# A change to a kernel

A Trainium2 kernel in raw Bass. Each change is traced through the code before it is run; then its result is given, and at the end why.

## The inputs

From the reference program:

~~~python
kernel_name = 'mk_adaln_d1_jaxref_r4_8b40f5'
~~~

The reference program's inputs, by name, type and shape:

~~~text
L0_attn_x: float32 [4, 1024, 256]
L0_attn_Wq: float32 [256, 256]
L0_attn_bq: float32 [256]
L0_attn_Wk: float32 [256, 256]
L0_attn_bk: float32 [256]
L0_attn_Wv: float32 [256, 256]
L0_attn_bv: float32 [256]
L0_ffn_gate_w: float32 [256, 8]
L0_ffn_dense_1_w: float32 [8, 1024, 256]
L0_ffn_dense_1_b: float32 [8, 1024]
L0_ffn_dense_2_w: float32 [8, 256, 512]
L0_ffn_dense_2_b: float32 [8, 256]
L0_c: float32 [4, 256]
L0_wmod: float32 [256, 1536]
~~~

## The kernel

This version passes the check below. Parts that the changes do not touch are left out, as marked.

~~~python
import math
from contextlib import ExitStack
import numpy as np
import concourse.bass as bass
from concourse import mybir
ALU = mybir.AluOpType
ACT = mybir.ActivationFunctionType
F32 = mybir.dt.float32
BF16 = mybir.dt.bfloat16
FP16 = mybir.dt.float16
I32 = mybir.dt.int32
U32 = mybir.dt.uint32
AX_X = mybir.AxisListType.X
P = 128
BATCH, SEQ, D = 4, 1024, 256
TOKENS = BATCH * SEQ
KD = D // P
EXPERTS, HID = 8, 512
KF = HID // P
TOP_K = 2
BLK = 512
NBLK = TOKENS // BLK
TPB = BLK // P
# ... lines 24 to 30 stand in the diff
SX, SW, SH = 8.0, 64.0, 16.0
SUP = SX * SW
GLU_TOP = LIMIT / (1.0 + math.exp(-ALPHA * LIMIT))
QUAD = MOE_TILES // 4
TE = 4 * (QUAD + 2)
HI, LO = 0, 1
SPLIT = ((HI, HI), (LO, HI), (HI, LO))
WCH = 1024
# ... lines 39 to 51 left out
def adaln_moe_kernel(nc, x, wqkv, bqkv, gate_w, w1, b1, w2, b2, c_t, wmod, dft, idft, ident, tri, iota, out):
# ... lines 53 to 55 left out
    h_scratch = nc.dram_tensor("h_scratch", (TOKENS, 2 * D), FP16).ap()
    y_scratch = nc.dram_tensor("y_scratch", (PAIRS, D), F32).ap()
# ... lines 58 to 62 left out
    with ExitStack() as ctx:
        def sb(name, shape, dt=F32):
            return ctx.enter_context(nc.sbuf_tensor(name, shape, dt))
        def sem(name):
            return ctx.enter_context(nc.semaphore(name))
        def sems(name, n):
            return [sem(f"{name}{i}") for i in range(n)]
        w1_sb = sb("w1_sb", [P, 2, EXPERTS * KD * 2 * HID], FP16)
        w_stage = sb("w_stage", [P, 2, WCH])
        ident_sb = sb("ident_sb", [P, P])
        ident_h = sb("ident_h", [P, P], FP16)
# ... lines 74 to 76 left out
        region = sb("region", [P, REGION])
        cursor = [0]
        def carve(n):
            cursor[0] += n
            assert cursor[0] <= REGION, cursor
            return region[:, cursor[0] - n:cursor[0]]
# ... lines 83 to 101 left out
        NF = 2 * P + 1
# ... lines 103 to 128 left out
        c_sig = rec[:, 32:32 + KD * BATCH].rearrange("p (k b) -> p k b", k=KD)
        c_silu = rec[:, 48:48 + KD * BATCH].rearrange("p (k b) -> p k b", k=KD)
        gate_sb = rec[:, 64:64 + KD * EXPERTS].rearrange("p (k e) -> p k e", k=KD)
        cursor[0] = 0
# ... lines 133 to 146 stand in the diff
        x2_lo = cursor[0]
        GRP = 8
        d_x = carve(TILES * D).rearrange("p (t j d) -> p t j d", t=NBLK, j=TPB)
        cursor[0] = x2_lo
        best = carve(TILES * 8).rearrange("p (t e) -> p t e", e=8)
        best_i = carve(TILES * 8).bitcast(U32).rearrange("p (t e) -> p t e", e=8)
        pick = carve(PCOLS)
        onehot = carve(PCOLS * EXPERTS).rearrange("p (c e) -> p c e", e=EXPERTS)
        onehot_b = carve(PCOLS * EXPERTS // 2).bitcast(BF16)
        rank = carve(PCOLS * EXPERTS)
        tot = carve(PCOLS * EXPERTS).rearrange("p (c e) -> p c e", e=EXPERTS)
        cum = carve(EXPERTS * (PCOLS + 1)).rearrange("p (e c) -> p e c", e=EXPERTS)
        small = carve(16 * EXPERTS).rearrange("p (a e) -> p a e", e=EXPERTS)
        slot = carve(PCOLS)
        slot_i = carve(2 * PCOLS).bitcast(I32).rearrange("p (a c) -> p a c", a=2)
        slot_hl = carve(2 * PCOLS).rearrange("p (a c) -> p a c", a=2)
# ... lines 163 to 172 stand in the diff
        iota_all = carve(P + 1)
        iota_sb = iota_all[:, 0:P]
        pcol = iota_all[:, P:P + 1]
        cursor[0] = 0
        d_y = carve(NBLK * TOP_K * TPB * D).rearrange("p (t k j d) -> p t k j d", t=NBLK, k=TOP_K, j=TPB)
        ps = ctx.enter_context(nc.psum_tensor("ps", [P, 8, 512], F32))
        TP, OUT, ROT0 = 0, 2, 4
        def rot(item):
            return ps[:, ROT0 + place[item] % ROT, :]
# ... lines 182 to 199 left out
            sem(n) for n in "route cast_done rank_mm w_exp hi_made perm_mm tiles_ready w_sub".split())
        w_in = sems("w_in", 2)
        iota_in = sem("iota_in")
        w_scaled, w_hi, w_lo, gate_split, h2_hi, h2_lo, hid_hi, x2_in = (sem(n) for n in (
# ... lines 204 to 212 stand in the diff
        block = ctx.enter_context(nc.Block())
        def bank_free(e, item):
            n = place[item] - ROT
            if n >= 0:
# ... lines 217 to 220 left out
        W1_CHUNKS = EXPERTS * KD * 2 * HID // WCH
        W_CHUNKS = W1_CHUNKS + EXPERTS * KF * D // WCH
        def load_weights(sp, n):
# ... lines 224 to 228 left out
            sp.dma_start(w_stage[:, n % 2, :], src).then_inc(w_in[n % 2], 16)
# ... lines 230 to 234 left out
        def _(sp):
# ... lines 236 to 264 left out
            for e in range(EXPERTS):
                if 2 * NBLK + 2 + e < W_CHUNKS:
                    load_weights(sp, 2 * NBLK + 2 + e)
            sp.dma_start(b1_t.rearrange("p e a q -> p (e a q)"), b1).then_inc(bias_in, 16)
# ... lines 269 to 279 stand in the diff
            for t in range(NBLK):
                sp.wait_ge(d_ready, t + 1)
                sp.dma_start(out_blk[t], d_x[:, t]).then_inc(d_out, 16)
            sp.wait_ge(d_out, 16 * NBLK)
        @block.tensor
        def _(pe):
            def transform_weights():
                pe.wait_ge(const_in, 128)
                pe.wait_ge(wraw_in, 16)
                for c in range(3):
                    for kd in range(KD):
                        for ke in range(KD):
                            mm = pe.matmul(ps[:, c * KD + kd, 0:NF], wraw[:, c, ke, kd * P:(kd + 1) * P],
                                           dft_sb[:, ke, :], start=(ke == 0), stop=(ke == KD - 1))
                        mm.then_inc(pe_setup, 1)
                for r in range(3):
                    for ke in range(KD):
                        lhs = dft_sb[:, ke, r * P:(r + 1) * P] if r < 2 else alt_rep
                        mm = pe.matmul(ps[:, 6, 3 * r:3 * r + 3], lhs, bq_sb[:, ke, :],
                                       start=(ke == 0), stop=(ke == KD - 1))
                mm.then_inc(pe_setup, 1)
                pe.wait_ge(wmod_in, 16)
                pe.wait_ge(silu_done, 1)
                for w in range(2):
                    for kd in range(KD):
                        for ke in range(KD):
                            at = w * D + kd * P
                            mm = pe.matmul(ps[:, 7, (w * KD + kd) * BATCH:(w * KD + kd + 1) * BATCH],
                                           wmod_sb[:, ke, at:at + P], c_silu[:, ke, :],
                                           start=(ke == 0), stop=(ke == KD - 1))
                mm.then_inc(pe_setup, 1)
            def broadcast_modulation():
                pe.wait_ge(rep_done, 1)
                for b in range(BATCH):
                    for half in range(2):
                        n = 2 * b + half
                        pe.wait_ge(act_setup, n + 1)
                        for ke in range(KD):
                            mm = pe.matmul(ps[:, n, :], silu_rep[:, ke, b, :],
                                           wmod_sb[:, ke, (2 + 2 * half) * D:(4 + 2 * half) * D],
                                           start=(ke == 0), stop=(ke == KD - 1))
                        mm.then_inc(mod_mm, 1)
                pe.wait_ge(mod_copied, 2 * BATCH)
            def transpose_rows(src, t, done):
                for k in range(KD):
                    for j in range(TPB):
                        mm = pe.transpose(ps[:, TP + k, j * P:(j + 1) * P], src[:, j, k * P:(k + 1) * P],
                                          ident_sb[:])
                    mm.then_inc(done, 1)
            def project(t):
# ... lines 330 to 336 left out
                for i in range(6):
                    c, r = i // 2, i % 2
                    bank_free(pe, ("z", t, i))
                    for k in range(KD):
                        mm = pe.matmul(rot(("z", t, i)), w_spec[:, c, k, r * P:(r + 1) * P], h_t[:, k, :],
# ... lines 342 to 344 left out
                for j in range(TPB):
                    for k in range(KD):
                        mm = pe.matmul(rot(("ny", t, 0))[:, 3 * j:3 * j + 3], h_t[:, k, j * P:(j + 1) * P],
# ... lines 348 to 355 left out
            def gate_rows(t):
                pe.wait_ge(h2_lo, t + 1)
                pe.wait_ge(ht_ready, KD * min(t + 4, NBLK))
                for k in range(KD):
                    bank = ps[:, TP + k, :].bitcast(FP16)
                    for a in (HI, LO):
                        for j in range(TPB):
                            mm = pe.transpose(bank[:, a * BLK + j * P:a * BLK + (j + 1) * P],
                                              h2_parts[:, j, a, k * P:(k + 1) * P], ident_h[:])
                    mm.then_inc(tp2_done, 1)
            def gate(t):
                pe.wait_ge(h2t_ready, KD * (t + 1))
                bank_free(pe, ("gate", t, 0))
                for j in range(TPB):
                    n = 0
                    for k in range(KD):
                        cols = h_t[:, k, :].bitcast(FP16)
                        for xa, wa in SPLIT:
                            mm = pe.matmul(rot(("gate", t, 0))[:, j * EXPERTS:(j + 1) * EXPERTS],
# ... lines 375 to 377 left out
                mm.then_inc(gate_mm, 1)
            def nyquist_row(t):
                pe.wait_ge(ny_done, t + 1)
                bank_free(pe, ("row", t, 0))
                for j in range(TPB):
                    mm = pe.transpose(rot(("row", t, 0))[0:1, j * P:(j + 1) * P], ny_g[:, j:j + 1], ident_sb[:])
                mm.then_inc(row_mm, 1)
            def inverse(t):
# ... lines 386 to 390 left out
                for j in range(TPB):
                    for r in range(2):
                        mm = pe.matmul(ps[:, OUT + j // 2, (j % 2) * D:(j % 2 + 1) * D],
                                       prod[:, 0, r, j * P:(j + 1) * P], idft_ga[:, (t // 2) % 2, r, :],
                                       start=(r == 0), stop=(r == 1))
                mm.then_inc(idft_done, 1)
# ... lines 397 to 409 left out
                    inverse(t)
            pe.wait_ge(cast_done, 1)
            pe.matmul(ps[:, 0, :], tri_b[:, 0, :], onehot_b, start=True, stop=True)
            pe.matmul(ps[:, 1, :], tri_b[:, 1, :], onehot_b, start=True, stop=True).then_inc(rank_mm, 1)
# ... lines 414 to 485 stand in the diff
            nc.scalar.activation(c_sig, c_sb, ACT.Sigmoid).then_inc(sig_done, 1)
            for n in range(6):
                act.wait_ge(pe_setup, n + 1)
                nc.scalar.activation(w_spec[:, n // KD, n % KD, :], ps[:, n, 0:NF], ACT.Copy).then_inc(act_setup, 1)
            act.wait_ge(pe_setup, 7)
            nc.scalar.activation(bias_f, ps[:, 6, 0:9], ACT.Copy).then_inc(act_setup, 1)
            act.wait_ge(pe_setup, 8)
            nc.scalar.activation(sca_t.rearrange("p w k b -> p (w k b)"), ps[:, 7, 0:4 * BATCH],
                                 ACT.Copy).then_inc(act_setup, 1)
            for b in range(BATCH):
                act.wait_ge(mod_mm, 2 * b + 1)
                nc.scalar.activation(mod_bc[:, b, 0:2, :], ps[:, 2 * b, :].rearrange("p (m d) -> p m d", m=2),
                                     ACT.Copy).then_inc(mod_copied, 1)
                act.wait_ge(mod_mm, 2 * b + 2)
                nc.scalar.activation(mod_bc[:, b, 2, :], ps[:, 2 * b + 1, 0:D], ACT.Copy)
                nc.scalar.activation(gb_bc[:, b, :], ps[:, 2 * b + 1, D:2 * D], ACT.Copy).then_inc(mod_copied, 1)
# ... lines 502 to 504 left out
            def spectra(t):
# ... lines 506 to 508 left out
                for k in range(KD):
# ... lines 510 to 514 left out
                    nc.scalar.activation(h_t[:, k, :], ps[:, TP + k, :], ACT.Identity,
                                         bias=sca_t[:, 0, k, b:b + 1],
                                         scale=sca_t[:, 1, k, b:b + 1]).then_inc(ht_ready, 1)
            def evacuate(t):
# ... lines 519 to 521 left out
                for i in range(6):
                    c, r = i // 2, i % 2
                    act.wait_ge(z_mm, 6 * t + i + 1)
                    nc.scalar.activation(z[:, t % 2, c, r, :], rot(("z", t, i)), ACT.Identity,
                                         bias=bias_f[:, 3 * r + c:3 * r + c + 1]).then_inc(z_ready, 1)
# ... lines 527 to 538 left out
            def gate_rows(t):
                for k in range(KD):
# ... lines 541 to 543 left out
                    nc.scalar.activation(h_t[:, k, :].bitcast(FP16), ps[:, TP + k, :].bitcast(FP16),
                                         ACT.Copy).then_inc(h2t_ready, 1)
            def gate(t):
                act.wait_ge(gate_mm, t + 1)
                nc.scalar.activation(gates[:, t * TPB:(t + 1) * TPB, :],
                                     rot(("gate", t, 0))[:, 0:TPB * EXPERTS].rearrange("p (j e) -> p j e", j=TPB),
                                     ACT.Copy, scale=1.0 / (SX * SW)).then_inc(gate_ready, 1)
            def split_rows(t):
# ... lines 552 to 555 left out
                nc.scalar.activation(h2_parts[:, :, HI, :], x2, ACT.Copy).then_inc(h2_hi, 1)
            def split_weights(n):
                act.wait_ge(w_in[n % 2], 16 * (n // 2 + 1))
                nc.scalar.activation(w_stage[:, n % 2, :], w_stage[:, n % 2, :], ACT.Copy,
                                     scale=SW).then_inc(w_scaled, 1)
                act.wait_ge(w_scaled, n + 1)
                nc.scalar.activation(parts_of(n)[HI], w_stage[:, n % 2, :], ACT.Copy).then_inc(w_hi, 1)
            def nyquist_row(t):
                act.wait_ge(row_mm, t + 1)
                act.wait_ge(g_ready, 2 * (t + 1))
                nc.scalar.activation(prod[0:1, 0, IM, :], rot(("row", t, 0))[0:1, :], ACT.Copy).then_inc(row_ready, 1)
# ... lines 567 to 591 left out
            for n in range(2 * NBLK, W_CHUNKS):
                split_weights(n)
            act.wait_ge(w_sub, 1)
            nc.scalar.activation(pw_tmp[:, 1, :], pw_tmp[:, 0, :], ACT.Exp).then_inc(w_exp, 1)
# ... lines 596 to 643 stand in the diff
                    nc.scalar.activation(d_y[:, t, 0, j, :], d_y[:, t, 0, j, :], ACT.Copy,
                                         scale=pair_w[:, 0, t * TPB + j:t * TPB + j + 1]).then_inc(d_w1, 1)
        @block.vector
        def _(dve):
            V = nc.vector
            dve.wait_ge(sig_done, 1)
            V.tensor_tensor(c_silu, c_sb, c_sig, ALU.mult).then_inc(silu_done, 1)
            dve.wait_ge(silu_done, 1)
            V.tensor_copy(silu_rep, c_silu.unsqueeze(3).to_broadcast([P, KD, BATCH, P])).then_inc(rep_done, 1)
            V.tensor_copy(ident_h[:], ident_sb[:]).then_inc(gate_split, 1)
            V.tensor_scalar(gate_sb, gate_sb, SW, None, ALU.mult).then_inc(gate_split, 1)
            dve.wait_ge(gate_split, 2)
            V.tensor_copy(gate_h[:, HI], gate_sb).then_inc(gate_split, 1)
            dve.wait_ge(gate_split, 3)
            V.tensor_tensor(gate_h[:, LO], gate_sb, gate_h[:, HI], ALU.subtract).then_inc(gate_split, 1)
            dve.wait_ge(act_setup, 8)
            V.tensor_scalar(sca_t[:, 1], sca_t[:, 1], 1.0, None, ALU.add).then_inc(mod_ready, 1)
            def clamp_gain(g, n):
                V.tensor_scalar(mod_tmp, g, 0.0, 2.0, ALU.is_ge, ALU.mult).then_inc(mod_ready, 1)
# ... lines 663 to 668 left out
                V.scalar_tensor_tensor(out=g, in0=mod_tmp, scalar=-1.0, in1=g, op0=ALU.add,
                                       op1=ALU.mult).then_inc(mod_ready, 1)
                dve.wait_ge(mod_ready, n + 4)
            def modulation():
# ... lines 673 to 675 left out
                V.tensor_scalar(mod_bc[:, :, 2, :], mod_bc[:, :, 2, :], 1.0, SX, ALU.add, ALU.mult).then_inc(mod_ready, 1)
                V.tensor_scalar(mod_bc[:, :, 1, :], mod_bc[:, :, 1, :], SX, None, ALU.mult).then_inc(mod_ready, 1)
            def moments(src, w, t, s_stats, s_agg, s_var, mvt, sd):
# ... lines 679 to 684 left out
                V.tensor_scalar(sd, mvt[:, :, 1], EPS_LN, None, ALU.add).then_inc(s_var, 1)
# ... lines 686 to 688 left out
            def ln1_rows(t):
# ... lines 690 to 694 left out
                for j in range(TPB):
                    V.tensor_scalar(n_sb[:, j, :], x_sb[:, t % XS, j, :], mv1[:, t % 2, j, 0:1],
                                    rstd[:, t % 2, j:j + 1], ALU.subtract, ALU.mult).then_inc(n_ready, 1)
# ... lines 698 to 772 left out
            def ln2_rows(t):
# ... lines 774 to 781 left out
                for j in range(TPB):
                    dve.wait_ge(h2_mid, TPB * t + j + 1)
                    V.scalar_tensor_tensor(out=x2[:, j, :], in0=x2[:, j, :], scalar=rstd[:, 2, j:j + 1],
                                           in1=mod_bc[:, b, 1, :], op0=ALU.mult, op1=ALU.add).then_inc(h2_ready, 1)
# ... lines 786 to 809 left out
            def step(ins):
                steps[0] += 1
                ins.then_inc(route, 1)
                dve.wait_ge(route, steps[0])
# ... lines 814 to 818 left out
            for t in range(TILES):
                ins = V.max(best[:, t, :], gates[:, t, :])
            step(ins)
            for t in range(TILES):
                ins = V.max_index(best_i[:, t, :], best[:, t, :], gates[:, t, :])
# ... lines 824 to 829 left out
            step(V.tensor_scalar(strict_f, iota_sb, pcol, None, ALU.is_gt))
            step(V.tensor_copy(tri_b[:, 0, :], strict_f))
            step(V.memset(tri_b[:, 1, :], 1.0))
            V.tensor_copy(onehot_b, onehot.rearrange("p c e -> p (c e)")).then_inc(cast_done, 1)
            dve.wait_ge(rank_mm, 1)
            step(V.tensor_copy(rank, ps[:, 0, :]))
            step(V.tensor_copy(tot.rearrange("p c e -> p (c e)"), ps[:, 1, :]))
            step(V.memset(cum[:, :, 0:1], 0.0))
            for e in range(EXPERTS):
# ... lines 839 to 851 stand in the diff
                                 ALU.add))
            step(V.tensor_tensor(rank_v, rank_v, onehot, ALU.mult))
            step(V.tensor_reduce(slot, rank_v, AX_X, ALU.add))
            step(V.tensor_copy(slot_i[:, 0, :], slot))
            step(V.tensor_scalar(slot_i[:, 1, :], slot_i[:, 0, :], 7, None, ALU.logical_shift_right))
            step(V.tensor_copy(slot_hl[:, 1, :], slot_i[:, 1, :]))
            step(V.scalar_tensor_tensor(out=slot_hl[:, 0, :], in0=slot_hl[:, 1, :], scalar=-float(P), in1=slot,
                                        op0=ALU.mult, op1=ALU.add))
            step(V.tensor_scalar(small[:, 6, 0:1], pcol, 1.0, None, ALU.add))
            step(V.tensor_scalar(pair_no, iota_sb[:, 0:PCOLS], float(P), None, ALU.mult))
            step(V.tensor_scalar(pair_no, pair_no, small[:, 6, 0:1], None, ALU.add))
            for c in range(PCOLS):
                g = c // GRP % 2
                if c % GRP == 0:
                    if c >= 2 * GRP:
# ... lines 867 to 873 stand in the diff
            step(V.tensor_reduce(tile_e, te_cmp, AX_X, ALU.add))
# ... lines 875 to 891 stand in the diff
            step(V.tensor_scalar(perm[:, 2, :], perm[:, 0, :], float(TOKENS + 1), -float(TOKENS), ALU.is_ge, ALU.mult))
            step(V.scalar_tensor_tensor(out=perm[:, 1, :], in0=perm[:, 0, :], scalar=-1.0, in1=perm[:, 2, :],
                                        op0=ALU.add, op1=ALU.add))
            V.tensor_scalar(gather_idx, perm[:, 1, :], 0.0, None, ALU.max).then_inc(tiles_ready, 1)
            dve.wait_ge(tiles_ready, 4)
            dve.wait_ge(bias_in, 16 * 2)
# ... lines 898 to 948 stand in the diff
                    dve.wait_ge(d_w1, n + 1)
                    V.scalar_tensor_tensor(out=d_y[:, t, 0, j, :], in0=d_y[:, t, 1, j, :],
                                           scalar=pair_w[:, 1, n:n + 1], in1=d_y[:, t, 0, j, :],
                                           op0=ALU.mult, op1=ALU.add).then_inc(d_w2, 1)
                dve.wait_ge(d_w2, TPB * (t + 1))
                V.tensor_tensor(d_y[:, t, 0], d_y[:, t, 0], gb_bc[:, t // 2, :].unsqueeze(1).to_broadcast([P, TPB, D]),
                                ALU.mult).then_inc(d_gb, 1)
# ... lines 956 to 958 left out
                V.tensor_tensor(d_x[:, t], d_y[:, t, 0], d_x[:, t], ALU.add).then_inc(d_ready, 1)
        @block.gpsimd
        def _(pool):
            G = nc.gpsimd
            def low_weights(n):
                pool.wait_ge(w_hi, n + 1)
                hi, lo = parts_of(n)
                G.tensor_tensor(lo, w_stage[:, n % 2, :], hi, ALU.subtract).then_inc(w_lo, 1)
            def magnitudes(t):
                pool.wait_ge(sq_ready, 3 * (t + 1))
                G.tensor_tensor(mag[:, t % 2], sq[:, :, RE, :], sq[:, :, IM, :], ALU.add).then_inc(mag_ready, 1)
            def low_rows(t):
                pool.wait_ge(h2_hi, t + 1)
                G.tensor_tensor(h2_parts[:, :, LO, :], x2, h2_parts[:, :, HI, :], ALU.subtract).then_inc(h2_lo, 1)
            magnitudes(0)
            pool.wait_ge(mod_ready, 11)
            for t in range(NBLK):
                s, b = t % 2, t // 2
                if s == 0:
                    if b >= 2:
                        pool.wait_ge(idft_done, 2 * (b - 1))
                    for r in range(2):
                        ins = G.tensor_tensor(idft_ga[:, b % 2, r, :], idft_sb[:, r, :], mod_bc[:, b, 0, :], ALU.mult)
                    ins.then_inc(ga_ready, 1)
                pool.wait_ge(rq_ready, t + 1)
                for r in range(2):
                    ins = G.tensor_tensor(z[:, s, QRY, r, :], z[:, s, QRY, r, :], mag[:, s, QRY, :], ALU.mult)
                ins.then_inc(uq_ready, 1)
                pool.wait_ge(uq_ready, t + 1)
                pool.wait_ge(scan_ready, 2 * (t + 1))
                for a in range(2):
                    for r in range(2):
                        ins = G.tensor_tensor(prod[:, a, r, :], s_run[:, s, a, :], z[:, s, QRY, r, :], ALU.mult)
                    ins.then_inc(x1_ready, 1)
# ... lines 993 to 998 left out
            low_rows(NBLK - 1)
            for n in range(2 * NBLK, W_CHUNKS):
                low_weights(n)
# ... lines 1002 to 1017 stand in the diff
            for t in range(MOE_TILES):
                scatter(t)
                if t + LEAD < MOE_TILES:
                    gather(t + LEAD)
def constants():
    f32 = np.float32
    e, k = np.arange(D), np.arange(P)
    turn = 2.0 * np.pi * ((e[:, None] * k[None, :]) % D) / D
# ... lines 1026 to 1071 left out
~~~

## The check

Each version is built for the chip and then run in the instruction-level simulator with its race detector on. The run must end, and the outputs must be finite and agree with the reference within bounds. A version can fail by a data race, a semaphore race, a deadlock, NaN or inf, wrong values, a read of memory that it has not written, or a refusal by the build. The simulator fills memory that was never written with NaN and refuses most reads of bytes that still belong to an earlier tile.

## Change 1, to the kernel above

~~~diff
--- before.py
+++ after.py
@@ -24,7 +24,10 @@
 TILES = TOKENS // P
 PAIRS = TOKENS * TOP_K
 PCOLS = PAIRS // P
-MOE_TILES = PAIRS // P + EXPERTS - 1
+SUB = 2
+MT = SUB * P
+MOE_TILES = PAIRS // MT + EXPERTS - 1
+SLOT_COLS = SUB * MOE_TILES
 EPS_UNIT, EPS_LN = 1e-8, 1e-5
 ALPHA, LIMIT = 1.702, 9.0
 KEY, VAL, QRY = 0, 1, 2
@@ -133,14 +136,14 @@
         w2_sb = carve(EXPERTS * KF * D).bitcast(FP16).rearrange("p (a n) -> p a n", a=2)
         b1_t = carve(EXPERTS * 2 * KF).rearrange("p (e a q) -> p e a q", e=EXPERTS, a=2)
         b2_bc = carve(EXPERTS * D)
-        xg = carve(4 * D).bitcast(FP16).rearrange("p (s d) -> p s d", s=4)
-        xg_t = carve(2 * D).bitcast(FP16).rearrange("p (s n) -> p s n", s=2)
-        gs = carve(2 * HID).rearrange("p (s n) -> p s n", s=2)
-        vv = carve(2 * HID).rearrange("p (s n) -> p s n", s=2)
-        hid = carve(4 * HID).bitcast(FP16).rearrange("p (s a n) -> p s a n", s=4, a=2)
-        y_sb = w_stage[:, 1, 0:2 * D].rearrange("p (s d) -> p s d", s=2)
-        gather_idx = carve(MOE_TILES).bitcast(I32)
-        scatter_idx = carve(MOE_TILES).bitcast(I32)
+        xg = carve(4 * SUB * D).bitcast(FP16).rearrange("p (s u d) -> p s u d", s=4, u=SUB)
+        xg_t = carve(2 * SUB * D).bitcast(FP16).rearrange("p (s n) -> p s n", s=2)
+        gs = carve(SUB * HID).rearrange("p (f n) -> p f n", f=KF)
+        vv = carve(2 * SUB * HID).rearrange("p (s f n) -> p s f n", s=2, f=KF)
+        hid = carve(2 * SUB * HID).bitcast(FP16).rearrange("p (s a f n) -> p s a f n", s=2, a=2, f=KF)
+        y_sb = w_stage[:, 1, 0:2 * SUB * D].rearrange("p (s u d) -> p s u d", s=2, u=SUB)
+        gather_idx = carve(SLOT_COLS).bitcast(I32)
+        scatter_idx = carve(SLOT_COLS).bitcast(I32)
         te_word = carve(QUAD + 1).bitcast(I32)
         cursor[0] = NBLK * TOP_K * TPB * D
         pair_w = carve(PCOLS).rearrange("p (k t) -> p k t", k=TOP_K)
@@ -163,10 +166,10 @@
         tri_b = carve(P).bitcast(BF16).rearrange("p (a n) -> p a n", a=2)
         pw_tmp = carve(2 * TILES).rearrange("p (a t) -> p a t", a=2)
         lo_hot = carve(2 * GRP * P).rearrange("p (s c n) -> p s c n", s=2, c=GRP)
-        hi_hot = carve(2 * GRP * MOE_TILES).rearrange("p (s c n) -> p s c n", s=2, c=GRP)
+        hi_hot = carve(2 * GRP * SLOT_COLS).rearrange("p (s c n) -> p s c n", s=2, c=GRP)
         pair_no = carve(PCOLS)
         te_cmp = carve(TE * EXPERTS).rearrange("p (i e) -> p i e", e=EXPERTS)
-        perm = carve(3 * MOE_TILES).rearrange("p (a i) -> p a i", a=3)
+        perm = carve(3 * SLOT_COLS).rearrange("p (a i) -> p a i", a=3)
         tile_e = carve(TE)
         words = carve(QUAD + 1)
         strict_f = carve(P)
@@ -204,9 +207,9 @@
             "w_scaled w_hi w_lo gate_split h2_hi h2_lo hid_hi x2_in").split())
         gathered = sems("gathered", 4)
         scattered = sems("scattered", 2)
-        (xg_tp, xgt_ready, up_g, up_v, gs_ready, gs_clip, v_ready, v_last, h_ready, hid_ready, down_done,
+        (xg_tp, xgt_ready, up_g, up_v, gs_ready, gs_clip, v_ready, h_ready, hid_ready, down_done,
          y_ready, b1_ready) = (sem(n) for n in (
-            "xg_tp xgt_ready up_g up_v gs_ready gs_clip v_ready v_last h_ready hid_ready down_done "
+            "xg_tp xgt_ready up_g up_v gs_ready gs_clip v_ready h_ready hid_ready down_done "
             "y_ready b1_ready").split())
         d_in, d_out = sems("d_in", NBLK), sem("d_out")
         d_w1, d_w2, d_gb, d_ready = (sem(n) for n in "d_w1 d_w2 d_gb d_ready".split())
@@ -269,11 +272,11 @@
             sp.dma_start(b2_bc, b2.partition_broadcast(P)).then_inc(bias_in, 16)
             sp.wait_ge(tiles_ready, 4)
             for t in range(NBLK):
-                sp.wait_ge(y_ready, MOE_TILES // NBLK * t + 1)
+                sp.wait_ge(y_ready, SLOT_COLS // NBLK * t + 1)
                 sp.dma_start(d_x[:, t], xs_blk[t]).then_inc(x2_in, 16)
-            sp.wait_ge(y_ready, MOE_TILES)
+            sp.wait_ge(y_ready, SLOT_COLS)
             for i in range(2):
-                sp.wait_ge(scattered[i], 16 * ((MOE_TILES + 1 - i) // 2))
+                sp.wait_ge(scattered[i], 16 * SUB * ((MOE_TILES + 1 - i) // 2))
             for t in range(NBLK):
                 for k in range(TOP_K):
                     sp.dma_start(d_y[:, t, k], y_blk[k, t]).then_inc(d_in[t], 16)
@@ -414,72 +417,75 @@
             for c in range(PCOLS):
                 g = c // GRP % 2
                 pe.wait_ge(hi_made, c + 1)
-                pe.matmul(ps[:, 2, 0:MOE_TILES], lo_hot[:, g, c % GRP, :], hi_hot[:, g, c % GRP, :],
+                pe.matmul(ps[:, 2, 0:SLOT_COLS], lo_hot[:, g, c % GRP, :], hi_hot[:, g, c % GRP, :],
                           start=(c == 0), stop=(c == PCOLS - 1)).then_inc(perm_mm, 1)
             XT, YB, GV = 0, 2, 4
             def rows_in(wait, s, q):
                 pe.wait_ge(gathered[q], wait)
                 for c in range(2 * KD):
-                    mm = pe.transpose(ps[:, XT + s, :].bitcast(FP16)[:, c * P:(c + 1) * P],
-                                      xg[:, q, c * P:(c + 1) * P], ident_h[:])
+                    for u in range(SUB):
+                        mm = pe.transpose(ps[:, XT + s, :].bitcast(FP16)[:, c * MT + u * P:c * MT + (u + 1) * P],
+                                          xg[:, q, u, c * P:(c + 1) * P], ident_h[:])
                 mm.then_inc(xg_tp, 1)
             def up(t, s, e):
                 pe.wait_ge(xgt_ready, t + 1)
-                for a, freed, done in ((0, gs_ready, up_g), (1, v_last, up_v)):
-                    if not isinstance(t, int) or t >= 2:
-                        pe.wait_ge(freed, t - 1)
-                    for f in range(KF):
-                        n = 0
-                        for k in range(KD):
-                            for wa in (HI, LO):
-                                w = w1_sb[:, wa, bass.ds(e * (KD * 2 * HID) + (k * 2 + a) * HID + f * P, P)]
-                                for xa in (HI, LO)[:2 - wa]:
-                                    mm = pe.matmul(ps[:, GV + 2 * s + a, f * P:(f + 1) * P], w,
-                                                   xg_t[:, s, (xa * KD + k) * P:(xa * KD + k + 1) * P],
-                                                   start=(n == 0), stop=(n == 3 * KD - 1))
-                                    n += 1
-                    mm.then_inc(done, 1)
-            def down(t, s, q, e):
+                for half in range(2):
+                    for a, freed, done in ((0, gs_ready, up_g), (1, v_ready, up_v)):
+                        if not isinstance(t, int) or t >= 1:
+                            pe.wait_ge(freed, 2 * t + half - 1)
+                        for f in (2 * half, 2 * half + 1):
+                            n = 0
+                            for k in range(KD):
+                                for wa in (HI, LO):
+                                    w = w1_sb[:, wa, bass.ds(e * (KD * 2 * HID) + (k * 2 + a) * HID + f * P, P)]
+                                    for xa in (HI, LO)[:2 - wa]:
+                                        mm = pe.matmul(ps[:, GV + 2 * half + a, (f % 2) * MT:(f % 2 + 1) * MT], w,
+                                                       xg_t[:, s, (xa * KD + k) * MT:(xa * KD + k + 1) * MT],
+                                                       start=(n == 0), stop=(n == 3 * KD - 1))
+                                        n += 1
+                        mm.then_inc(done, 1)
+            def down(t, s, e):
                 pe.wait_ge(hid_ready, t + 1)
                 if not isinstance(t, int) or t >= 2:
-                    pe.wait_ge(y_ready, t - 1)
-                n = 0
-                for k in range(KF):
-                    for wa in (HI, LO):
-                        w = w2_sb[:, wa, bass.ds(e * (KF * D) + k * D, D)]
-                        for xa in (HI, LO)[:2 - wa]:
-                            mm = pe.matmul(ps[:, YB + s, 0:D], hid[:, q, xa, k * P:(k + 1) * P], w,
-                                           start=(n == 0), stop=(n == 3 * KF - 1))
-                            n += 1
+                    pe.wait_ge(y_ready, SUB * (t - 1))
+                for u in range(SUB):
+                    n = 0
+                    for k in range(KF):
+                        for wa in (HI, LO):
+                            w = w2_sb[:, wa, bass.ds(e * (KF * D) + k * D, D)]
+                            for xa in (HI, LO)[:2 - wa]:
+                                mm = pe.matmul(ps[:, YB + s, u * D:(u + 1) * D], hid[:, s, xa, k, u * P:(u + 1) * P], w,
+                                               start=(n == 0), stop=(n == 3 * KF - 1))
+                                n += 1
                 mm.then_inc(down_done, 1)
             def experts(n):
-                word = pe.value_load(te_word[0:1, bass.ds(n, 1)], min_val=0, max_val=0x777777)
-                return [word >> (4 * m) & 7 for m in range(6)]
+                word = pe.value_load(te_word[0:1, bass.ds(n, 1)], min_val=0, max_val=0x77777)
+                return [word >> (4 * m) & 7 for m in range(5)]
             def four_turns(n):
                 e = experts(n)
                 for m in range(4):
                     t = 4 * n + m
-                    up(t + 2, m % 2, e[m + 2])
-                    rows_in(16 * (n + 1 + (m + 3) // 4), (m + 3) % 2, (m + 3) % 4)
-                    down(t, m % 2, m, e[m])
+                    up(t + 1, (m + 1) % 2, e[m + 1])
+                    rows_in(16 * SUB * (n + 1 + (m + 2) // 4), m % 2, (m + 2) % 4)
+                    down(t, m % 2, e[m])
             pe.wait_ge(w_hi, W_CHUNKS)
             pe.wait_ge(w_lo, W_CHUNKS)
             pe.wait_ge(tiles_ready, 4)
-            rows_in(16, 0, 0)
-            rows_in(16, 1, 1)
+            rows_in(16 * SUB, 0, 0)
+            rows_in(16 * SUB, 1, 1)
             e = experts(0)
             up(0, 0, e[0])
-            pe.wait_ge(xgt_ready, 1)
-            rows_in(16, 0, 2)
-            up(1, 1, e[1])
             four_turns(0)
             with pe.Fori(1, QUAD) as n:
                 four_turns(n)
             e = experts(QUAD)
             t = 4 * QUAD
+            up(t + 1, 1, e[1])
+            rows_in(16 * SUB * (QUAD + 1), 0, 2)
+            down(t, 0, e[0])
             up(t + 2, 0, e[2])
-            for m in range(3):
-                down(t + m, m % 2, m, e[m])
+            down(t + 1, 1, e[1])
+            down(t + 2, 0, e[2])
         @block.scalar
         def _(act):
             act.wait_ge(const_in, 128)
@@ -596,48 +602,50 @@
             def rows_in(t, s):
                 act.wait_ge(xg_tp, t + 1)
                 if not isinstance(t, int) or t >= 2:
-                    act.wait_ge(up_v, t - 1)
-                nc.scalar.activation(xg_t[:, s, :], ps[:, s, :].bitcast(FP16)[:, 0:2 * D], ACT.Copy).then_inc(xgt_ready, 1)
-            def gate_half(t, s, e):
-                act.wait_ge(up_g, t + 1)
+                    act.wait_ge(up_v, 2 * (t - 1))
+                nc.scalar.activation(xg_t[:, s, :], ps[:, s, :].bitcast(FP16), ACT.Copy).then_inc(xgt_ready, 1)
+            def gate_half(t, e):
+                for half in range(2):
+                    act.wait_ge(up_g, 2 * t + half + 1)
+                    if half == 0 and (not isinstance(t, int) or t >= 1):
+                        act.wait_ge(h_ready, t)
+                    for f in range(2):
+                        ins = nc.scalar.activation(gs[:, 2 * half + f, :], ps[:, 4 + 2 * half, f * MT:(f + 1) * MT],
+                                                   ACT.Gelu_apprx_sigmoid, scale=1.0 / SUP,
+                                                   bias=b1_t[:, bass.ds(e, 1), 0, 2 * half + f])
+                    ins.then_inc(gs_ready, 1)
+            def high(t, s):
+                act.wait_ge(h_ready, t + 1)
                 if not isinstance(t, int) or t >= 2:
-                    act.wait_ge(h_ready, t - 1)
-                for f in range(KF):
-                    ins = nc.scalar.activation(gs[:, s, f * P:(f + 1) * P], ps[:, 4 + 2 * s, f * P:(f + 1) * P],
-                                               ACT.Gelu_apprx_sigmoid, scale=1.0 / SUP,
-                                               bias=b1_t[:, bass.ds(e, 1), 0, f])
-                ins.then_inc(gs_ready, 1)
-            def high(t, s, q):
-                act.wait_ge(h_ready, t + 1)
-                if not isinstance(t, int) or t >= 4:
-                    act.wait_ge(down_done, t - 3)
-                nc.scalar.activation(hid[:, q, HI, :], vv[:, s, :], ACT.Copy, scale=SH / SUP).then_inc(hid_hi, 1)
+                    act.wait_ge(down_done, t - 1)
+                nc.scalar.activation(hid[:, s, HI], vv[:, s], ACT.Copy, scale=SH / SUP).then_inc(hid_hi, 1)
             def experts(n):
-                word = act.value_load(te_word[0:1, bass.ds(n, 1)], min_val=0, max_val=0x777777)
-                return [word >> (4 * m) & 7 for m in range(6)]
+                word = act.value_load(te_word[0:1, bass.ds(n, 1)], min_val=0, max_val=0x77777)
+                return [word >> (4 * m) & 7 for m in range(5)]
             def four_turns(n):
                 e = experts(n)
                 for m in range(4):
                     t = 4 * n + m
-                    gate_half(t + 2, m % 2, e[m + 2])
-                    rows_in(t + 3, (m + 3) % 2)
-                    high(t + 2, m % 2, (m + 2) % 4)
+                    gate_half(t + 1, e[m + 1])
+                    rows_in(t + 2, m % 2)
+                    high(t + 1, (m + 1) % 2)
             act.wait_ge(tiles_ready, 4)
             act.wait_ge(bias_in, 16 * 2)
             rows_in(0, 0)
             rows_in(1, 1)
             e = experts(0)
-            gate_half(0, 0, e[0])
-            rows_in(2, 0)
-            high(0, 0, 0)
-            gate_half(1, 1, e[1])
-            high(1, 1, 1)
+            gate_half(0, e[0])
+            high(0, 0)
             four_turns(0)
             with act.Fori(1, QUAD) as n:
                 four_turns(n)
             e = experts(QUAD)
-            gate_half(MOE_TILES - 1, 0, e[2])
-            high(MOE_TILES - 1, 0, 2)
+            t = 4 * QUAD
+            gate_half(t + 1, e[1])
+            rows_in(t + 2, 0)
+            high(t + 1, 1)
+            gate_half(t + 2, e[2])
+            high(t + 2, 0)
             for t in range(NBLK):
                 act.wait_ge(d_in[t], 16 * TOP_K)
                 for j in range(TPB):
@@ -839,13 +847,13 @@
                 ins = V.tensor_tensor_scan(cum[:, e, 1:PCOLS + 1], tot[:, :, e], tot[:, :, e], 0.0,
                                            ALU.add, ALU.bypass)
             step(ins)
-            step(V.tensor_scalar(small[:, 0, :].bitcast(I32), cum[:, :, PCOLS], float(P - 1), None, ALU.add))
-            step(V.tensor_scalar(small[:, 1, :].bitcast(I32), small[:, 0, :].bitcast(I32), 7, None,
+            step(V.tensor_scalar(small[:, 0, :].bitcast(I32), cum[:, :, PCOLS], float(MT - 1), None, ALU.add))
+            step(V.tensor_scalar(small[:, 1, :].bitcast(I32), small[:, 0, :].bitcast(I32), 8, None,
                                  ALU.logical_shift_right))
             step(V.tensor_copy(small[:, 2, :], small[:, 1, :].bitcast(I32)))
             step(V.tensor_tensor_scan(small[:, 3, :], small[:, 2, :], small[:, 2, :], 0.0, ALU.add, ALU.bypass))
             step(V.tensor_tensor(small[:, 4, :], small[:, 3, :], small[:, 2, :], ALU.subtract))
-            step(V.tensor_scalar(small[:, 5, :], small[:, 4, :], float(P), None, ALU.mult))
+            step(V.tensor_scalar(small[:, 5, :], small[:, 4, :], float(MT), None, ALU.mult))
             rank_v = rank.rearrange("p (c e) -> p c e", e=EXPERTS)
             step(V.tensor_tensor(rank_v, rank_v, cum[:, :, 0:PCOLS].rearrange("p e c -> p c e"), ALU.add))
             step(V.tensor_tensor(rank_v, rank_v, small[:, 5, :].unsqueeze(1).to_broadcast([P, PCOLS, EXPERTS]),
@@ -867,7 +875,7 @@
                         dve.wait_ge(perm_mm, c - GRP)
                     V.tensor_tensor(lo_hot[:, g], iota_sb.unsqueeze(1).to_broadcast([P, GRP, P]),
                                     slot_hl[:, 0, c:c + GRP].unsqueeze(2).to_broadcast([P, GRP, P]), ALU.is_equal)
-                V.tensor_scalar(hi_hot[:, g, c % GRP, :], iota_sb[:, 0:MOE_TILES], slot_hl[:, 1, c:c + 1],
+                V.tensor_scalar(hi_hot[:, g, c % GRP, :], iota_sb[:, 0:SLOT_COLS], slot_hl[:, 1, c:c + 1],
                                 pair_no[:, c:c + 1], ALU.is_equal, ALU.mult).then_inc(hi_made, 1)
             step(V.tensor_tensor(te_cmp, iota_sb[:, 0:TE].unsqueeze(2).to_broadcast([P, TE, EXPERTS]),
                                  small[:, 3, :].unsqueeze(1).to_broadcast([P, TE, EXPERTS]), ALU.is_ge))
@@ -875,17 +883,17 @@
             step(V.tensor_scalar(tile_e, tile_e, float(EXPERTS - 1), None, ALU.min))
             fours = tile_e.rearrange("p (n m) -> p n m", m=4)
             step(V.tensor_copy(words, fours[:, 0:QUAD + 1, 0]))
-            for m in range(1, 5):
+            for m in range(1, 4):
                 step(V.scalar_tensor_tensor(out=words, in0=fours[:, m // 4:m // 4 + QUAD + 1, m % 4],
                                             scalar=float(16 ** m), in1=words, op0=ALU.mult, op1=ALU.add))
-            V.scalar_tensor_tensor(out=te_word, in0=fours[:, 1:QUAD + 2, 1], scalar=float(16 ** 5), in1=words,
+            V.scalar_tensor_tensor(out=te_word, in0=fours[:, 1:QUAD + 2, 0], scalar=float(16 ** 4), in1=words,
                                    op0=ALU.mult, op1=ALU.add).then_inc(tiles_ready, 1)
             dve.wait_ge(w_exp, 1)
             step(V.tensor_scalar(pw_tmp[:, 0, :], pw_tmp[:, 1, :], 1.0, None, ALU.add))
             step(V.reciprocal(pair_w[:, 0, :], pw_tmp[:, 0, :]))
             V.tensor_tensor(pair_w[:, 1, :], pair_w[:, 0, :], pw_tmp[:, 1, :], ALU.mult).then_inc(tiles_ready, 1)
             dve.wait_ge(perm_mm, PCOLS)
-            step(V.tensor_copy(perm[:, 0, :], ps[:, 2, 0:MOE_TILES]))
+            step(V.tensor_copy(perm[:, 0, :], ps[:, 2, 0:SLOT_COLS]))
             step(V.tensor_scalar(perm[:, 1, :], perm[:, 0, :], 0.0, float(PAIRS + 1), ALU.is_equal, ALU.mult))
             V.scalar_tensor_tensor(out=scatter_idx, in0=perm[:, 0, :], scalar=-1.0, in1=perm[:, 1, :],
                                    op0=ALU.add, op1=ALU.add).then_inc(tiles_ready, 1)
@@ -898,51 +906,54 @@
             V.tensor_scalar(b1_t[:, :, 1, :], b1_t[:, :, 1, :], 1.0, SUP, ALU.add, ALU.mult).then_inc(b1_ready, 1)
             dve.wait_ge(b1_ready, 1)
             def hidden(t, s, e):
-                dve.wait_ge(up_v, t + 1)
-                for f in range(KF):
-                    ins = V.tensor_scalar(vv[:, s, f * P:(f + 1) * P], ps[:, 5 + 2 * s, f * P:(f + 1) * P],
-                                          b1_t[:, bass.ds(e, 1), 1, f], (LIMIT + 1.0) * SUP, ALU.add, ALU.min)
-                ins.then_inc(v_last, 1)
-                dve.wait_ge(gs_ready, t + 1)
-                V.tensor_scalar(gs[:, s, :], gs[:, s, :], GLU_TOP, None, ALU.min).then_inc(gs_clip, 1)
+                for half in range(2):
+                    dve.wait_ge(up_v, 2 * t + half + 1)
+                    for f in range(2):
+                        ins = V.tensor_scalar(vv[:, s, 2 * half + f, :], ps[:, 5 + 2 * half, f * MT:(f + 1) * MT],
+                                              b1_t[:, bass.ds(e, 1), 1, 2 * half + f], (LIMIT + 1.0) * SUP,
+                                              ALU.add, ALU.min)
+                    ins.then_inc(v_ready, 1)
+                dve.wait_ge(gs_ready, 2 * t + 2)
+                V.tensor_scalar(gs, gs, GLU_TOP, None, ALU.min).then_inc(gs_clip, 1)
                 dve.wait_ge(gs_clip, t + 1)
-                dve.wait_ge(v_last, t + 1)
-                V.scalar_tensor_tensor(out=vv[:, s, :], in0=vv[:, s, :], scalar=(1.0 - LIMIT) * SUP, in1=gs[:, s, :],
+                dve.wait_ge(v_ready, 2 * t + 2)
+                V.scalar_tensor_tensor(out=vv[:, s], in0=vv[:, s], scalar=(1.0 - LIMIT) * SUP, in1=gs,
                                        op0=ALU.max, op1=ALU.mult).then_inc(h_ready, 1)
-            def low(t, s, q):
+            def low(t, s):
                 dve.wait_ge(hid_hi, t + 1)
-                V.scalar_tensor_tensor(out=hid[:, q, LO, :], in0=vv[:, s, :], scalar=SH / SUP, in1=hid[:, q, HI, :],
+                V.scalar_tensor_tensor(out=hid[:, s, LO], in0=vv[:, s], scalar=SH / SUP, in1=hid[:, s, HI],
                                        op0=ALU.mult, op1=ALU.subtract).then_inc(hid_ready, 1)
             def rows_out(t, s, e, free):
                 if free is not None:
                     dve.wait_ge(scattered[s], free)
                 dve.wait_ge(down_done, t + 1)
-                V.scalar_tensor_tensor(out=y_sb[:, s, :], in0=ps[:, 2 + s, 0:D], scalar=1.0 / (SH * SW),
-                                       in1=b2_bc[:, bass.ds(e * D, D)], op0=ALU.mult, op1=ALU.add).then_inc(y_ready, 1)
+                for u in range(SUB):
+                    V.scalar_tensor_tensor(out=y_sb[:, s, u, :], in0=ps[:, 2 + s, u * D:(u + 1) * D],
+                                           scalar=1.0 / (SH * SW), in1=b2_bc[:, bass.ds(e * D, D)],
+                                           op0=ALU.mult, op1=ALU.add).then_inc(y_ready, 1)
             def experts(n):
-                word = dve.value_load(te_word[0:1, bass.ds(n, 1)], min_val=0, max_val=0x777777)
-                return [word >> (4 * m) & 7 for m in range(6)]
+                word = dve.value_load(te_word[0:1, bass.ds(n, 1)], min_val=0, max_val=0x77777)
+                return [word >> (4 * m) & 7 for m in range(5)]
+            def turn(t, s, e_up, e_down, free):
+                hidden(t + 1, 1 - s, e_up)
+                rows_out(t, s, e_down, free)
+                low(t + 1, 1 - s)
             def four_turns(n, first=False):
                 e = experts(n)
                 for m in range(4):
                     t = 4 * n + m
-                    hidden(t + 2, m % 2, e[m + 2])
-                    rows_out(t, m % 2, e[m], None if first and m < 2 else 16 * (2 * n + m // 2))
-                    low(t + 2, m % 2, (m + 2) % 4)
+                    turn(t, m % 2, e[m + 1], e[m], None if first and m < 2 else 16 * SUB * (2 * n + m // 2))
             e = experts(0)
-            for t in range(2):
-                hidden(t, t, e[t])
-                low(t, t, t)
+            hidden(0, 0, e[0])
+            low(0, 0)
             four_turns(0, first=True)
             with dve.Fori(1, QUAD) as n:
                 four_turns(n)
             e = experts(QUAD)
             t = 4 * QUAD
-            hidden(t + 2, 0, e[2])
-            rows_out(t, 0, e[0], 16 * (t // 2))
-            low(t + 2, 0, 2)
-            for m in range(1, 3):
-                rows_out(t + m, m % 2, e[m], 16 * ((t + m) // 2))
+            for m in range(2):
+                turn(t + m, m, e[m + 1], e[m], 16 * SUB * ((t + m) // 2))
+            rows_out(t + 2, 0, e[2], 16 * SUB * ((t + 2) // 2))
             for t in range(NBLK):
                 for j in range(TPB):
                     n = t * TPB + j
@@ -1002,16 +1013,20 @@
             def gather(t):
                 if t >= 4:
                     pool.wait_ge(xg_tp, t - 3)
-                G.indirect_dma_start(out=xg[:, t % 4, :], out_offset=None, in_=h_scratch,
-                                     in_offset=bass.IndirectOffsetOnAxis(ap=gather_idx[:, t:t + 1], axis=0)
-                                     ).then_inc(gathered[t % 4], 16)
+                for u in range(SUB):
+                    at = SUB * t + u
+                    G.indirect_dma_start(out=xg[:, t % 4, u, :], out_offset=None, in_=h_scratch,
+                                         in_offset=bass.IndirectOffsetOnAxis(ap=gather_idx[:, at:at + 1], axis=0)
+                                         ).then_inc(gathered[t % 4], 16)
             def scatter(t):
-                pool.wait_ge(y_ready, t + 1)
-                G.indirect_dma_start(out=y_scratch,
-                                     out_offset=bass.IndirectOffsetOnAxis(ap=scatter_idx[:, t:t + 1], axis=0),
-                                     in_=y_sb[:, t % 2, :], in_offset=None, bounds_check=PAIRS - 1,
-                                     oob_is_err=False).then_inc(scattered[t % 2], 16)
-            LEAD = 6
+                for u in range(SUB):
+                    at = SUB * t + u
+                    pool.wait_ge(y_ready, at + 1)
+                    G.indirect_dma_start(out=y_scratch,
+                                         out_offset=bass.IndirectOffsetOnAxis(ap=scatter_idx[:, at:at + 1], axis=0),
+                                         in_=y_sb[:, t % 2, u, :], in_offset=None, bounds_check=PAIRS - 1,
+                                         oob_is_err=False).then_inc(scattered[t % 2], 16)
+            LEAD = 4
             pool.wait_ge(tiles_ready, 4)
             for t in range(LEAD):
                 gather(t)
~~~

### Trace

1. Hunks in order.
   - Constants: MT = 256, MOE_TILES = 8192/256 + 7 = 39 (was 71), SLOT_COLS = 78, QUAD = 9 (was 17), TE = 44.
   - Carves: `xg`, `xg_t`, `gs`, `vv`, `hid`, `y_sb`, `gather_idx`, `scatter_idx` and `te_word` are resized; the fixed reset `cursor[0] = NBLK * TOP_K * TPB * D` stays.
   - `hi_hot` and `perm` widen to 78 columns.
   - `v_last` is dropped and `v_ready` takes its role.
   - SP: `y_ready` and `scattered` thresholds.
   - PE: banks 0-1 (transposes), 2-3 (down), 4-7 (up, now split by half), and a lead of one tile.
   - ACT: `rows_in`, `gate_half`, `high` and the tail.
   - DVE: slot arithmetic (255, shift 8, 256), five-nibble words, `hidden`, `low`, `rows_out`.
   - Pool: two gathers and two scatters per tile, LEAD 4.

2. PSUM shapes. `rows_in` writes FP16 columns c*256+u*128, at most 1024 FP16 = 2048 bytes, one bank. `up` writes `ps[:, GV + 2 * half + a, (f % 2) * MT:...]`, banks 4 to 7, 512 fp32 each. `down` writes two 256-column groups in bank 2 or 3, one after the other. The second group's start flag clears the bank's bits but not its data, as the Trainium skill's PSUM page states, and the first group is finished by then. These fit.

3. PSUM reuse. Does PE overwrite bank 4 under a reader? For t = 1, half 0 it waits `gs_ready >= 1`, which is the ACT read of tile 0 half 0; half 1 waits 2. For t = 38, half 1 it waits 76, while tile 37 half 1 makes 2*38 = 76. `v_ready` counts alike. `down(2)` waits `y_ready >= 2`, both sub-tiles of tile 0. Ordered.

4. SBUF slots inside the pipeline. `gs` is now single: ACT waits `h_ready >= t` before tile t, and `h_ready` follows DVE's last read of `gs`. `hid[:, s, HI]` waits `down_done >= t - 1`, i.e. tile t-2 consumed. `xg_t` waits `up_v >= 2*(t-1)`, i.e. tile t-2 done. `vv[:, s]` is rewritten by `hidden(t)` after DVE's own `low(t-2)`, whose `hid_ready` PE `down(t-2)` awaited before the `down_done` that DVE's `rows_out(t-2)` waits for, while `high(t-2)` was covered by `hid_hi`. These close.

5. DMA counts. `gathered[q]` gets 32 per tile; PE waits 32*(n+1+(m+2)//4), e.g. tile 2 at n = 0, m = 0 waits 32, and tile 4 at m = 2 waits 64. A slot's next gathers wait `xg_tp >= t - 3`, after the earlier pair was consumed, so the two cannot fill each other's count. `scattered[s]` for t = 2 waits 32; t = 38 waits 32*19 = 608. Sound.

6. Words. `fours` has 44/4 = 11 rows, and `fours[:, 1:QUAD + 2, 0]` takes rows 1 to 10. Five nibbles, at most 0x77777, are exact in fp32. Tail tiles 36, 37, 38 use e[0..2] on PE, ACT and DVE alike. Consistent.

7. Space. The overall REGION constant is not printed, but the local layout after the printed `cursor[0] = 0` can be summed in fp32 columns. `w2_sb` 0-8192, `b1_t` to 8256, `b2_bc` to 10304.
   - Before: xg 1024, xg_t 512, gs 1024, vv 1024, hid 2048, indices 142, te_word 18, ending at 16096.
   - After: xg 2048 to 12352, xg_t 1024 to 13376, gs 1024 to 14400, vv 2048 to 16448, hid 2048 to 18496, gather_idx to 18574, scatter_idx to 18652, te_word to 18662.

8. The reset sets the cursor to 8*2*4*256 = 16384. Before, 16096 lay below it; now 18662 lies above. So does anything after the reset share bytes with live buffers? `pair_w` takes 16384-16448, which is the last 64 columns of `vv` slot 1. `x2_lo` is 16448, and `d_x = carve(TILES * D)` takes 16448-24640, which covers all of `hid`, `gather_idx`, `scatter_idx` and `te_word`.

9. Is `d_x` live during the expert loop? SP runs `sp.wait_ge(y_ready, SLOT_COLS // NBLK * t + 1)` then `sp.dma_start(d_x[:, t], xs_blk[t])`. For t = 0 the threshold is 1, met by the first sub-tile of tile 0. The DMA writes 16448-17472, exactly `hid` slot 0 (1024 columns). Tile 2 uses that slot: ACT `high(2, 0)` waits `h_ready >= 3` and `down_done >= 1`, DVE `low` waits `hid_hi`, and PE `down(2)` waits `hid_ready`. None waits on `x2_in`, and SP waits on nothing from tile 2. The write is unordered with the ACT write, the DVE write and the PE reads. For t = 1, threshold 10 (inside tile 4), the DMA writes `hid` slot 1.

10. t = 2, threshold 19 (tile 9), writes 18496-19520, over both index arrays and `te_word`, still read by Pool gathers and scatters and by `value_load` on three engines. Row numbers and expert words would become float data, unordered with those readers.

11. `pair_w`: DVE writes it in routing, then `hidden(1, 1, ...)` writes `vv[:, 1, 3, :]`, columns 16192-16448, over it. The final weights read `vv` leftovers, which are wrong values even with no race. This shows only at the end.

12. Could the routing temporaries clash earlier? `tot` spans 18304-18816 and shares bytes with `gather_idx`, but its scan read precedes on DVE with `step` waits. `cum` spans 18816-19336, above 18662. `perm` lies beyond it. `best` to `rank` sit under `hid`, and their last reads come before `tiles_ready` 4, which the expert loop awaits. No earlier fault.

13. Weighing: the DMA into `d_x[:, 0]` against the `hid` slot 0 accesses of tile 2 has no ordering edge on any schedule, and it arises at the first finished sub-tile. The clobbered indices and `pair_w` come later. The forecast is a reported data race in SBUF between the SP load of `d_x` and the expert loop's `hid` traffic, ahead of wrong values or bad indices.

Verdict before the run: it fails with a data race (chance of passing: 3 in 100).

### Result

The version failed with a data race.

~~~text
RaceCondition: Single-core race (core 0)
WRITE(region) without proper synchronization with prior op WRITE(region) that updates x2_in to 16, but this WRITE only waited on x2_in >= 0. The prior op is SDMA packets on HWDGE queue of SP (qSPDynamicHW) engines 0,1,2,3,4,5,6,7,8,9,10,11,12,13,14,15 (#61 on engine 0).
Prior Instruction I-180 :  SP DMACopy wait:S[y_ready]>=1 out=[dt.float32@region_set+16448:[[33296, 128], [256, 4], [1, 256]]] in=[dt.float32@x_scratch_set:[[256, 128], [32768, 4], [1, 256]]] queue=qSPDynamicHW mode=Copy oob_is_err=True cce_op=AluOpType.bypass single_packet=False ant_dge_precooked=True  update:S[x2_in]+=16
Current Instruction I-5641 : ACT Activation wait:S[down_done]>=1 out=[dt.float16@region_set+32896:[[66592, 128], [1, 1024]]] in=[dt.float32@region_set+14400:[[33296, 128], [1, 1024]], 0, 0.03125, 0] func=ActivationFunctionType.Copy  update:S[hid_hi]++1
~~~

## Trying a fix

Step 9 found it: I-180 is the SP load of `d_x[:, 0]` at column 16448, and I-5641 is tile 2's `high` into that slot (FP16 offset 32896 is 2 × 16448). Steps 8, 10 and 11 require both `d_x` and `pair_w` beyond 18662.

~~~diff
--- before.py
+++ after.py
@@ -146,7 +146,7 @@
         scatter_idx = carve(SLOT_COLS).bitcast(I32)
         te_word = carve(QUAD + 1).bitcast(I32)
-        cursor[0] = NBLK * TOP_K * TPB * D
+        assert cursor[0] >= NBLK * TOP_K * TPB * D
         pair_w = carve(PCOLS).rearrange("p (k t) -> p k t", k=TOP_K)
-        x2_lo = cursor[0]
+        x2_lo = NBLK * TOP_K * TPB * D + PCOLS
         GRP = 8
         d_x = carve(TILES * D).rearrange("p (t j d) -> p t j d", t=NBLK, j=TPB)
~~~

`pair_w` moves to 18662-18726, inside `tot`, whose scan has finished before that write. `d_x` takes 18726-26918, below the message's row length 33296, and clears `vv`, `hid`, the indices and `te_word`. Routing temporaries and `iota_all` keep their places. The main risk is a left-out owner of columns 24640-26918 that lives past routing, or a second fault in the expert pipeline; the printed counts show neither. Chance of passing: 84 in 100.

The patched version passed the check.

The pass bears out that moving `pair_w` and `d_x` off the loop buffers suffices; it was not run on a chip. The patch cures the fault, with no added wait. It gives up space: `d_x` now ends at 26918 instead of 24640. Routing temporaries still start at 16448, under `hid` and the indices, which the order in step 12 permits. That no left-out buffer in 24640-26918 outlives routing was left open as a risk; the check reported no conflict there.

## Why change 1 failed

The deciding rule is in the code and the message: one range, two writers, no ordering wait. Before the change only space protected these lines: the expert-loop carves ended at 16096, below the reset at 16384, so `d_x` needed no wait on the loop. A chip would be harmed too: either write can destroy the other's data, and `pair_w` is overwritten by `vv` in program order on DVE.

The trace in hindsight. Step 8 decided it, by comparing 18662 with 16384, and step 9 named the very pair that the check reported. The recount agrees: 8192 + 64 + 2048 = 10304, then 2048, 1024, 1024, 2048, 2048, 78, 78 and 10 give 18662. Step 1 slips in listing `gs` and `hid` as resized: their carves stay at 1024 and 2048 columns, as step 7 counts, and only their slot layout changes. Step 6 is loose: the tail on ACT uses only e[1] and e[2], since `gate_half` for tile 36 took e[4] of the word before. Step 13 is wrong to place the clobbering of `pair_w` later: DVE runs `hidden(1, 1, ...)` before `rows_out(0, ...)`, so `vv` is written over `pair_w` before the first `y_ready` lets SP load `d_x[:, 0]`. Only the effect shows later, as step 11 says.

The further faults in steps 10 and 11 (`d_x` over the index arrays and `te_word`; `vv` over `pair_w`) were not reported, since the run stopped first. The patched version has neither, because `pair_w` starts at 18662 and `d_x` at 18726. Step 12 still holds there, since the routing temporaries did not move, and it matters for `pair_w` as well: its new columns lie in `tot`, which is dead after the scan. Step 7 left the total of REGION open; the row step 33296 in the message supplies it, and the new end 26918 is below it.

To carry over. When a change enlarges buffers carved before a hard-coded cursor reset, add up their new end and compare it with the reset; where it passes the reset, check which later buffers share bytes with them and whether every use of the one's data is ordered before the first write of the other. Where both hold data that is still needed, as `pair_w` and `vv` did, no order helps, and they need separate space.
